# A change to a kernel

A Trainium2 kernel in raw Bass. Each change is traced through the code before it is run; then its result is given, and at the end why.

## The inputs

The reference program's inputs, by name, type and shape:

~~~text
x: float32 [6250, 96]
src: int32 [100000]
dst: int32 [100000]
edge_attr_32: float32 [100000, 32]
edge_weight: float32 [100000]
L0_gnn_mW1: float32 [128, 96]
L0_gnn_mb1: float32 [96]
L0_gnn_mW2: float32 [96, 96]
L0_gnn_mb2: float32 [96]
L0_gnn_gW1: float32 [128, 96]
L0_gnn_gb1: float32 [96]
L0_gnn_gW2: float32 [96, 1]
L0_gnn_gb2: float32 [1]
L0_gnn_uW1: float32 [192, 96]
L0_gnn_ub1: float32 [96]
L0_gnn_uW2: float32 [96, 96]
L0_gnn_ub2: float32 [96]
L0_gnn_ln_g: float32 [96]
L0_gnn_ln_b: float32 [96]
L1_gnn_W: float32 [96, 96]
L1_gnn_b: float32 [96]
~~~

## The kernel

This version passes the check below. Parts that the changes do not touch are left out, as marked.

~~~python
import concourse.bass as bass
from concourse import mybir
from contextlib import ExitStack
P = 128
N, E = 6250, 100000
ND, ED = 96, 32
TG = 8
GE = TG * P
TURNS = -(-E // (2 * GE))
NG = 2 * TURNS
NT = NG * TG
NB = -(-N // P)
NP = NB * P
W = 80
NW = -(-NP // W)
AW = NP + 2 * W
VC = ND + 2
HC = 2 * ND
SLOTS = 8
ROUNDS = NG // SLOTS
LEFT = NG % SLOTS
LAG = 2
LAST = 4
REST = NT - -(-E // P)
WD = 12
HH = -(-NB // 2)
HW = HH * WD
TW = TG * WD
# ... lines 29 to 35 left out
DENSE = [SITES[i] for i in SITE]
KIND = ["B" if (MAKE * d - MAKE) % len(SITE) < MAKE else "P" for d in range(len(SITE))]
NTURN = len(DENSE)
BUILT = [d for d in range(NTURN) if KIND[d] == "B"]
STORED = [d for d in range(NTURN) if KIND[d] == "P"]
# ... lines 41 to 47 stand in the diff
DT0 = len(SITES) * TG
DT = DT0 + NE * TG
CELL_AT = 2
BATCHES = NG - CELL_AT
MADE = (2, 3)
# ... lines 53 to 56 left out
WCH = 26
EPS = 1e-5
ROOT_SEED = float(0x5F3759DF)
def second_pass():
# ... lines 61 to 70 left out
    place = {g: n for n, g in enumerate(order)}
    added = {g: q for q, turn in enumerate(turns) for g in turn}
    parts = []
    for b in [0] + list(range(1, NB, 3)):
        n = 1 if b == 0 else 3
        needs = range(min(2 * (b + n - 1) + 3, NG))
        parts.append((b, n, max(added[g] for g in needs), max(place[g] for g in needs) + 1))
    return turns, place, parts
# ... lines 79 to 82 left out
def gnn_kernel(nc, t, out):
# ... lines 84 to 87 left out
    ds = bass.ds
    x1s_table = nc.dram_tensor("x1s_table", [NP, ND], fp32, kind="Internal").ap()
    x1s_early = nc.dram_tensor("x1s_early", [(DONE_B + 1) * P, ND], fp32, kind="Internal").ap()
    b_table = nc.dram_tensor("b_table", [len(STORED) * P, TG * CELLS], fp32, kind="Internal").ap()
    ctx = ExitStack()
    with ctx:
        def sb(name, shape, dt=fp32):
            return ctx.enter_context(nc.sbuf_tensor(name, shape, dt))
        def sem(name):
            return ctx.enter_context(nc.semaphore(name))
        ident = sb("ident", [P, P])
        before = sb("before", [P, NG])
# ... lines 100 to 136 left out
        wide = sb("wide", [P, NP])
        x_t = wide[0:ND + 1, :]
        x_nat = sb("x_nat", [P, NB, ND])
        x1b = sb("x1b", [P, NB, ND])
        dinv = sb("dinv", [P, NB])
        acc1 = sb("acc1", [VC, AW])
        idx = sb("idx", [P, NT], i32)
        idx_early = sb("idx_early", [P, NE * TG], i32)
        rows = [sb(f"rows{v}", [P, TG, ND]) for v in range(SLOTS)]
        edges_1 = sb("edges_1", [P, 2 * (GE + TG * HC + TG * VC)])
        HID0, VALS0 = 2 * GE, 2 * (GE + TG * HC)
        feat = [edges_1[:, GE * u:GE * (u + 1)] for u in range(2)]
        hid = [edges_1[:, HID0 + TG * HC * u:HID0 + TG * HC * (u + 1)].rearrange("p (k c) -> p k c", k=TG) for u in range(2)]
        vals = [edges_1[:, VALS0 + TG * VC * u:VALS0 + TG * VC * (u + 1)].rearrange("p (k c) -> p k c", k=TG) for u in range(2)]
        unit_b = [a[:, 0:TG * CELLS] for a in (edges_1, wide)]
        hot_place = shared[:, 0:TG * CELLS].rearrange("p (k c) -> p k c", k=2 * TG)
        hot_low = shared[:, TG * CELLS:TG * (CELLS + P)].rearrange("p (k c) -> p k c", k=TG)
        RING = sum(MADE)
        ring_place = shared[:, 0:RING * CELLS].rearrange("p (k c) -> p k c", k=2 * RING)
# ... lines 156 to 162 stand in the diff
        hot = [sb(f"hot{u}", [P, TG, W]) for u in range(2)]
        logit = [sb(f"logit{u}", [P, TG]) for u in range(2)]
        squash = [sb(f"squash{u}", [P, TG]) for u in range(2)]
        prod = sb("prod", [P, TG, ND])
# ... lines 167 to 173 left out
        node8 = shared[0:NG, 4300:4300 + TW].rearrange("p (k j) -> p k j", k=TG)
        node_of = sb("node_of", [TW, NG])
        src_low = sb("src_low", [P, DT])
        cell = sb("cell", [P, DT, 2])
        sum_rows = sb("sum_rows", [TW, ND])
        sum_cols = sb("sum_cols", [ND, TW])
        hot_node = sb("hot_node", [TW, W])
        far_rel = sb("far_rel", [P, TG])
        far_hot = shared[:, 3520:3520 + TG * W].rearrange("p (k w) -> p k w", k=TG)
        agg_t = sb("agg_t", [ND, 3 * P])
        upd_t = sb("upd_t", [ND + 1, 2 * P])
        wsum = sb("wsum", [P, 2 * P])
        h = sb("h", [P, LAST, ND])
        h_g = sb("h_g", [P, LAST, ND])
        h2 = sb("h2", [P, LAST, ND])
# ... lines 189 to 199 stand in the diff
        def psum_pair(name):
            return ctx.enter_context(nc.psum_tensor(name, [P, 2, 512], fp32))
        ps_pair = [psum_pair("ps_xt"), psum_pair("ps_hid")]
        ps_xt = [ps_pair[0][:, k, :] for k in range(2)]
# ... lines 204 to 206 left out
        ps_bt = psum("ps_bt")
        ps_bn = psum("ps_bn")
# ... lines 209 to 240 left out
        s_wsum = sem("s_wsum")
# ... lines 242 to 246 left out
        s_updr = sem("s_updr")
        s_xs = sem("s_xs")
        s_xst = sem("s_xst")
        s_xstc = sem("s_xstc")
        s_xsw = sem("s_xsw")
# ... lines 252 to 291 left out
        def run(eng, step1, step2, end1, usual2, even=None, odd=None, block1_a=None, block1_b=None, close1=None, finish1=None,
                block2_a=None, block2_b=None, close2=None):
            def beside(g):
                lag = even if g % 2 == 0 else odd
                return None if lag is None or g // 2 < lag else g // 2 - lag
            def general(step, first, block_a, block_b, close, finish):
                for v in range(first, SLOTS):
                    step(0, v, False, None)
                with eng.Fori(1, ROUNDS) as k:
                    for v in range(SLOTS):
                        step(k, v, False, None)
                for v in range(LEFT):
                    step(ROUNDS, v, False, None)
                if close is not None:
                    close()
                block_a(0)
                with eng.Fori(1, NB) as b:
                    block_a(b)
                    if block_b is not None:
                        block_b(b - 1)
                if block_b is not None:
                    block_b(NB - 1)
                if finish is not None:
                    finish()
            step1(0, 0, True, None)
            eng.wait_ge(s_steer, 1)
            hard = eng.value_load(steer[0:1, 3 * NG:3 * NG + 1], min_val=0, max_val=NG * NW)
            with eng.If(hard < 1):
                for g in range(1, NG):
                    step1(g // SLOTS, g % SLOTS, True, beside(g))
                end1()
                usual2()
            with eng.Else():
                general(step1, 1, block1_a, block1_b, close1, finish1)
                general(step2, 0, block2_a, block2_b, close2, None)
        def group_rows(k, v):
            last = isinstance(k, int) and SLOTS * k + v == NG - 1
            return 16 * (TG * (k + 1) - (REST if last else 0))
# ... lines 330 to 332 left out
        x1s_view = x1s_table.rearrange("(b p) c -> p b c", p=P)
# ... lines 334 to 342 left out
        def raw_sums(d):
            return ps_pair[stored_at(d) % 2][0:ND, 0, 0:TW]
        WTS = [(w1[:, 0:ND], t["mW1"]), (w1[:, ND:HC], t["gW1"]),
# ... lines 346 to 352 left out
               (w_gcn[:, :], t["W"]), (ln_g[:, :], t["ln_g"]), (ln_b[:, :], t["ln_b"]),
# ... lines 354 to 358 left out
        def _(sp):
            sp.dma_start(idx[:, 0:IDX_FIRST], t["src_t"][:, 0:IDX_FIRST]).then_inc(s_idx[0], 16)
            sp.dma_start(dst_rows[:, :], t["dst_rows"]).then_inc(s_win_in, 16)
            sp.dma_start(feat[0][ND:P, :], edge_view[:, 0, :]).then_inc(s_edge[0], 16)
            for dst, src in WTS[:N_W1]:
                sp.dma_start(dst, src).then_inc(s_w1, 16)
            sp.dma_start(idx[:, IDX_FIRST:NT], t["src_t"][:, IDX_FIRST:NT]).then_inc(s_idx[1], 16)
            sp.dma_start(dst_i[:, :], t["dst_t"]).then_inc(s_dst, 16)
            sp.dma_start(weight[:, :], t["weight_t"]).then_inc(s_dst, 16)
            for dst, src in WTS[N_W1:]:
                sp.dma_start(dst, src).then_inc(s_wts, 16)
            sp.dma_start(feat[1][ND:P, :], edge_view[:, 1, :]).then_inc(s_edge[1], 16)
            sp.dma_start(x_t[:, :], t["x_t"]).then_inc(s_nodes, 16)
            sp.dma_start(x_nat[:, :, :], t["x_nat"].rearrange("(b p) c -> p b c", p=P)).then_inc(s_nodes, 16)
            sp.wait_ge(s_zero, 1)
            sp.dma_start(x1s_early[DONE_B * P:(DONE_B + 1) * P, :], y[:, 0, :]).then_inc(s_zeroed, 16)
            def load(d, h):
                if d < NTURN and KIND[d] == "P":
                    p, half = STORED.index(d), slice(TG * HW * h, TG * HW * (h + 1))
                    sp.dma_start(unit_b[d % 2][:, half], b_table[P * p:P * (p + 1), half]).then_inc(s_loaded[d % 2][h], 16)
            def outputs(q):
                for first, n, ready, _ in PARTS:
                    if ready == q:
                        for m in range(n):
                            sp.wait_ge(s_y, first + m + 1)
                            sp.dma_start(out_view[:, first + m, :], y[:, m, :]).then_inc(s_out, 16)
            def end1():
                for n in range(BATCHES):
                    for i in range(FIRST[n], FIRST[n + 1]):
                        p, k = i // TG, i % TG
# ... lines 389 to 395 stand in the diff
                for i in range(READY):
                    sp.wait_ge(s_stored[i], 16 * (FIRST[BATCHES] // READY))
# ... lines 398 to 406 stand in the diff
                    sp.wait_ge(s_rowsum, q + 1)
                    load(q + 2, 1)
                    outputs(q - 1)
                outputs(NTURN - 1)
            sp.wait_ge(s_steer, 1)
            hard = sp.value_load(steer[0:1, 3 * NG:3 * NG + 1], min_val=0, max_val=NG * NW)
            with sp.If(hard < 1):
                end1()
        @block.gpsimd
        def _(pool):
# ... lines 417 to 422 left out
            def gathers(g, slot, table, rows_sem, n):
                last = g == NG - 1
                for k in range(TG - (REST if last else 0)):
                    nc.gpsimd.indirect_dma_start(
                        out=rows[slot][:, k, :], out_offset=None, in_=table,
# ... lines 428 to 434 left out
            gathers(0, 0, t["x_nat"], s_rows, 0)
            n_const += const(nc.gpsimd.memset(ident[:, :], 0.0))
# ... lines 437 to 439 left out
            n_const += const(nc.gpsimd.iota(win_i[:, :], [[W, NW]], base=0, channel_multiplier=0))
            n_const += const(nc.gpsimd.iota(due_i[:, :], [[0, 1]], base=-P // 2, channel_multiplier=P // 2))
            pool.wait_ge(s_const, n_const)
            n_const += const(nc.gpsimd.affine_select(out=ident[:, :], in_=ident[:, :], compare_op=ALU.not_equal, fill=1.0,
# ... lines 444 to 449 left out
            for g in range(1, NG):
# ... lines 451 to 454 left out
                gathers(g, g % SLOTS, t["x_nat"], s_rows, g % SLOTS)
            pool.wait_ge(s_steer, 1)
            hard = pool.value_load(steer[0:1, 3 * NG:3 * NG + 1], min_val=0, max_val=NG * NW)
            with pool.If(hard < 1):
                pool.wait_ge(s_zeroed, 16)
                pool.wait_ge(s_early, 16 * DONE_B)
                for i in range(NE):
# ... lines 462 to 464 left out
                pool.wait_ge(s_xsw, 16 * NB)
                for i, g in enumerate(GATHERED):
                    if i >= SLOTS:
                        pool.wait_ge(s_acc2, PLACE[GATHERED[i - SLOTS]] + 1)
                    if i >= NE:
                        gathers(g, slot_of(i), x1s_table, s_rows2, i % SLOTS)
            with pool.Else():
                pool.wait_ge(s_xt, NG)
                pool.wait_ge(s_xsw, 16 * NB)
# ... lines 474 to 478 left out
        def _(pe):
            pe.wait_ge(s_const, N_CONST)
            pe.wait_ge(s_spread, 1)
            nc.tensor.matmul(ps_bn[:, 0:3 * NG + 1], ones[0:NG, :], spread[:, :], start=True, stop=True).then_inc(s_bcast, 1)
            pe.wait_ge(s_spread8, 1)
            nc.tensor.matmul(ps_bt[:, 0:DT], ones[0:NG, :], spread8[:, :], start=True, stop=True)
            nc.tensor.transpose(ps_bt[0:TW, DT:DT + NG], flat(node8[:, :, :]), ident[0:NG, 0:NG]).then_inc(s_bcast8, 1)
            def window(g, u, easy, lhs, rws, acc_sem, win_sem, far_hot_sem, far_win_sem):
                wait(pe, acc_sem, g)
                for k in range(TG):
                    mm = nc.tensor.matmul(ps_win[0:rws, 0:W], lhs[:, k, :], hot[u][:, k, :],
                                          start=(k == 0), stop=(k == TG - 1))
                mm.then_inc(win_sem, 1)
                if easy:
                    return
                more = pe.value_load(steer[0:1, ds(NG + g, 1)], min_val=0, max_val=NW - 1)
                with pe.If(more > 0):
                    done = pe.value_load(steer[0:1, ds(2 * NG + g, 1)], min_val=0, max_val=NW * NG)
                    with pe.Fori(1, more + 1) as w:
                        pe.wait_ge(far_hot_sem, done + w)
                        for k in range(TG):
                            mm = nc.tensor.matmul(ps_win[0:rws, 0:W], lhs[:, k, :], far_hot[:, k, :],
                                                  start=(k == 0), stop=(k == TG - 1))
                        mm.then_inc(far_win_sem, 1)
            def window1(g, u, easy):
                pe.wait_ge(s_vals, g + 1)
                window(g, u, easy, vals[u], VC, s_acc, s_win, s_far_hot, s_far_win)
            def transposes(k, v):
# ... lines 507 to 509 left out
                for m in range(TG):
                    mm = nc.tensor.transpose(ps_xt[m // 4][0:ND, P * (m % 4):P * (m % 4 + 1)], rows[v][:, m, :], ident[:, :])
                mm.then_inc(s_xt, 1)
            def step1(k, v, easy, b):
                g, u = SLOTS * k + v, v % 2
# ... lines 515 to 521 stand in the diff
                if building:
                    tile_cells(FIRST[n], 0, n, g)
                for half in range(2):
                    if half == 0:
                        if building and n > 0:
                            pe.wait_ge(s_tile_out, FIRST[n])
                        if isinstance(g, int) and g == 0:
# ... lines 529 to 543 left out
                    late = more or isinstance(g, int) and g >= NG - 2
                    if half == late and not (isinstance(g, int) and g == NG - 1):
# ... lines 546 to 548 left out
                    for also in beside[2 * half:2 * half + 2]:
                        if also is not None:
                            also()
                    if u == 0 and half == 0 and not (isinstance(g, int) and g == 0):
                        window1(g - 2, 0, easy)
                if u == 0 and not (isinstance(g, int) and g == 0):
                    window1(g - 1, 1, easy)
# ... lines 556 to 558 left out
            def tile_cells(i, pair, n, g):
                if i == FIRST[n]:
                    pe.wait_ge(s_tile_hot, n + 1)
                    pe.wait_ge(s_feat, g + 1)
                for m in range(2):
# ... lines 564 to 573 stand in the diff
                    pe.wait_ge(s_wts, WTS_LANDED)
                    pe.wait_ge(s_nodes, 32)
                    pe.wait_ge(s_fill, 1)
                wait(pe, s_xstc, copied)
                nc.tensor.matmul(ps_bt[0:ND, 0:P * n], mw2[:, :], acc1[0:ND + 1, ds(P * b, P * n)],
                                 start=True, stop=True).then_inc(s_agg, n)
            def upd_in(b, n, slot, read):
                pe.wait_ge(s_aggc, b + n)
                nc.tensor.matmul(ps_bt[0:ND, P * n:2 * P * n], uw1x[:, :], x_t[:, ds(P * b, P * n)], start=True, stop=False)
                nc.tensor.matmul(ps_bt[0:ND, P * n:2 * P * n], uw1a[:, :], agg_t[:, 0:P * n],
                                 start=False, stop=True).then_inc(s_upre, n)
                wait(pe, s_updr, read)
                pe.wait_ge(s_wsum, b + n)
                for m in range(n):
                    nc.tensor.matmul(ps_bn[:, VC * (slot + m) + ND:VC * (slot + m) + ND + 1], wsum[ND:VC, P * m:P * (m + 1)],
                                     pick_w[ND:VC, :], start=True, stop=True)
            def upd_out(b, n, slot):
                pe.wait_ge(s_ugelu, b + n)
                for m in range(n):
                    nc.tensor.matmul(ps_bn[:, VC * (slot + m):VC * (slot + m) + ND], upd_t[:, P * m:P * (m + 1)], uw2[:, :],
                                     start=True, stop=True).then_inc(s_upd, 1)
            def block1a(b):
                agg(b, 1, NG, b - 1)
                upd_in(b, 1, 0, b)
                upd_out(b, 1, 0)
# ... lines 599 to 610 left out
            def dense_sums(d, chunks):
                if d == 0 and chunks[0] == 0:
                    pe.wait_ge(s_xs, NB - LAST)
# ... lines 614 to 619 left out
                for c in chunks:
                    if KIND[d] == "P" and c % HH == 0:
                        pe.wait_ge(s_loaded[d % 2][c // HH], 16 * sum(e % 2 == d % 2 for e in STORED if e <= d))
                    if KIND[d] == "B":
                        mm = nc.tensor.matmul(ps_bt[0:TW, 0:ND], unit_b[d % 2][:, TW * c:TW * (c + 1)], x_nat[:, c, :],
                                              start=(c == 0), stop=(c == NB - 1))
                    else:
                        mm = nc.tensor.matmul(raw_sums(d), x_nat[:, c, :],
# ... lines 628 to 630 left out
                if chunks[-1] == NB - 1:
                    mm.then_inc(s_rowsum, 1)
            def close1():
                window1(NG - 2, 0, False)
                window1(NG - 1, 1, False)
# ... lines 636 to 652 stand in the diff
                nc.tensor.transpose(ps_bt[0:ND, 2 * P:3 * P], x_nat[:, b, :] if easy else xs[:, :], ident[:, :]).then_inc(s_xst, 1)
            def step2(k, v, easy, b):
                g, u = SLOTS * k + v, v % 2
                pe.wait_ge(s_rows2[v], group_rows(k, v))
                pe.wait_ge(s_hot2, g + 1)
                window(g, u, easy, rows[v], ND, s_acc2, s_win2[u], s_far_hot2, s_far_win2)
            def block2(b, n=1):
                pe.wait_ge(s_sum2, b + n)
                wait(pe, s_finr, b)
                for m in range(n):
                    nc.tensor.matmul(ps_bn[:, VC * m:VC * m + ND], agg_t[:, P * m:P * (m + 1)], w_gcn[:, :],
# ... lines 664 to 678 left out
            def turn_over(d):
                if KIND[d] == "P":
                    pe.wait_ge(s_raw, STORED.index(d) + 1)
                    wait(pe, s_rowsumc, d)
                    nc.tensor.transpose(ps_bt[0:TW, 0:ND], sum_cols[:, :], ident[0:ND, 0:ND]).then_inc(s_turned, 1)
            def place_sums(d):
# ... lines 685 to 687 left out
                nc.tensor.matmul(ps_win[0:ND, W * col:W * (col + 1)], sum_rows[:, :], hot_node[:, :],
                                 start=True, stop=True).then_inc(s_win3, 1)
            def gathered_sums(i, n, col):
# ... lines 691 to 694 left out
                for k in range(TG):
                    mm = nc.tensor.matmul(ps_win[0:ND, W * col:W * (col + 1)], rows[slot_of(i)][:, k, :], hot[i % 2][:, k, :],
# ... lines 697 to 708 left out
            def early_sums(e):
# ... lines 710 to 712 left out
                for c in range(LATE_B):
                    mm = nc.tensor.matmul(ps_bt[0:TW, ND * e:ND * (e + 1)], early_b[e % 2][:, TW * c:TW * (c + 1)],
                                          x_nat[:, DONE_B + c, :], start=(c == 0), stop=(c == LATE_B - 1))
                mm.then_inc(s_early_sums, 1)
            def early_placed():
                pe.wait_ge(s_early_rows, 1)
                pe.wait_ge(s_early_node, 1)
                for e in range(NE):
                    nc.tensor.matmul(ps_win[0:ND, W * (e + 1):W * (e + 2)], early_rows[:, e, :], early_node[:, e, :],
                                     start=True, stop=True)
            def early_part():
                early_cells(0)
                early_cells(1)
                for e in range(NE):
                    early_sums(e)
                    if e + 2 < NE:
# ... lines 729 to 734 left out
            def usual2():
                for q, turn in enumerate(TURNS2):
# ... lines 737 to 742 left out
                    elif q == 0:
                        pe.wait_ge(s_xs, NB)
                        dense_sums(0, range(NB - LAST, NB))
# ... lines 746 to 753 left out
                        outputs(q - 1)
                        dense_sums(q, range(SUMS_AFTER, NB))
                        if q == NTURN - 1:
                            gathered_of(turn)
# ... lines 758 to 764 stand in the diff
            def copy_rows(g, u):
                act.wait_ge(s_xt, g + 1)
                nc.scalar.activation(feat[u][0:ND, :].rearrange("p (m c) -> p m c", m=2), ps_pair[0][0:ND, :, :], ACT.Copy).then_inc(s_feat, 1)
            def step1(k, v, easy, b):
                g, u = SLOTS * k + v, v % 2
                if isinstance(g, int) and g == 0:
                    copy_rows(0, 0)
                wait(act, s_vals, g - 1)
                beside = spaced([] if b is None else [None, lambda: block1b(b)] if u == 0 else
                                [lambda: copy_sums(b, 1), None, lambda: upd_gelu(b, 1)])
                building = easy and g >= CELL_AT
# ... lines 776 to 779 left out
                for half in range(2):
# ... lines 781 to 785 left out
                    late = more or isinstance(g, int) and g >= NG - 2
                    if half == late and not (isinstance(g, int) and g == NG - 1):
                        copy_rows(g + 1, 1 - u)
                    if half == (0 if isinstance(g, int) and g == NG - 1 else u) and not (isinstance(g, int) and g == 0):
                        squash1(g - 1, 1 - u)
                    for also in beside[2 * half:2 * half + 2]:
                        if also is not None:
# ... lines 793 to 795 left out
                if not (isinstance(g, int) and g >= NG - 2):
                    act.dma_start(feat[u][ND:P, :], edge_view[:, ds(g + 2, 1), :].rearrange("p o c -> p (o c)")).then_inc(s_edge[u], 16)
# ... lines 798 to 800 left out
            def copy_sums(b, n):
                wait(act, s_upd, b)
                act.wait_ge(s_agg, b + n)
                nc.scalar.activation(agg_t[:, 0:P * n], ps_bt[0:ND, 0:P * n], ACT.Copy).then_inc(s_aggc, n)
                nc.scalar.activation(wsum[ND:VC, 0:P * n], acc1[ND:VC, ds(P * b, P * n)], ACT.Copy).then_inc(s_wsum, n)
            def upd_gelu(b, n):
                act.wait_ge(s_upre, b + n)
                nc.scalar.activation(upd_t[0:ND, 0:P * n], ps_bt[0:ND, P * n:2 * P * n], ACT.Gelu).then_inc(s_ugelu, n)
            def block1a(b):
                copy_sums(b, 1)
                upd_gelu(b, 1)
            def tile_copy(i, pair):
                act.wait_ge(s_tile_cells, i + 1)
                wait(act, s_stored[i % READY], 16 * (i // READY))
                nc.scalar.activation(ready_b[i % READY].rearrange("p (m x) -> p m x", m=2),
                                     ps_pair[pair][:, :, 0:HW], ACT.Copy).then_inc(s_tile_out, 1)
            def cells2(d, k):
                act.wait_ge(s_cells, TG * BUILT.index(d) + k + 1)
                nc.scalar.activation(unit_b[d % 2].rearrange("p (h c k j) -> p h c k j", h=2, k=TG, j=WD)[:, :, :, k, :],
                                     ps_pair[pair_of(d, k)][:, :, 0:HW].rearrange("p h (c j) -> p h c j", j=WD),
                                     ACT.Copy).then_inc(s_cellc, 1)
            def close1():
                squash1(NG - 1, 1)
            def end1():
                squash1(NG - 1, 1)
                copy_sums(NB - 2, 2)
# ... lines 827 to 838 stand in the diff
                act.dma_start(x1s_view[:, ds(b, 1), :], x_nat[:, ds(b, 1), :] if easy else xs[:, :].rearrange("p (o c) -> p o c", o=1)).then_inc(s_xsw, 16)
                act.wait_ge(s_xst, b + 1)
                nc.scalar.activation(acc1[0:ND, ds(P * b, P)], ps_bt[0:ND, 2 * P:3 * P], ACT.Copy).then_inc(s_xstc, 1)
            def step2(k, v, easy, b):
                pass
            def block2(b, added, n=1):
                act.wait_ge(s_acc2, added)
                wait(act, s_fin, b)
                nc.scalar.activation(agg_t[:, 0:P * n], acc1[0:ND, ds(P * b, P * n)], ACT.Copy).then_inc(s_sum2, n)
            def block2b(b):
                b = at(act, b)
                act.wait_ge(s_y, b + 1)
                act.dma_start(out_view[:, ds(b, 1), :], y[:, 0:1, :]).then_inc(s_out, 16)
# ... lines 852 to 855 left out
            def rows_done(d):
# ... lines 857 to 861 left out
                nc.scalar.activation(sum_rows[:, :], ps_bt[0:TW, 0:ND], ACT.Copy).then_inc(s_rowsumc, 1)
# ... lines 863 to 865 left out
            def dense2(d):
# ... lines 867 to 876 left out
                else:
# ... lines 878 to 881 left out
                    nc.scalar.activation(sum_cols[:, :], raw_sums(d), ACT.Copy).then_inc(s_raw, 1)
            def early_part():
                for e in range(NE):
                    act.wait_ge(s_early_cells, 2 * e + 2)
                    wait(act, s_early_sums, e - 1)
                    for m in range(2):
                        half = ps_pair[e % 2][:, m, 0:TG // 2 * LATE_C].rearrange("p (k c j) -> p c k j", k=TG // 2, j=WD)
                        made = early_b[e % 2].rearrange("p (c m k j) -> p c m k j", m=2, k=TG // 2, j=WD)[:, :, m, :, :]
                        done = nc.scalar.activation(made, half, ACT.Copy)
                    done.then_inc(s_early_out, 1)
                act.wait_ge(s_early_sums, NE)
                nc.scalar.activation(early_rows, ps_bt[0:TW, 0:NE * ND].rearrange("p (e c) -> p e c", e=NE), ACT.Copy).then_inc(s_early_rows, 1)
            def usual2():
                for q in range(NTURN):
                    dense2(q)
                    if q == FIRST_BUILT:
# ... lines 898 to 904 stand in the diff
        def _(dve):
            nc.vector.memset(b1_split[:, :, :], 0.0)
            nc.vector.memset(rin[:, :], 1.0)
            nc.vector.memset(chosen[:, :], 0.0)
# ... lines 909 to 932 left out
            link(nc.vector.tensor_tensor(chosen[:, :], chosen[:, :], ident[0:NG, 0:NG], ALU.mult))
# ... lines 934 to 939 left out
            nc.vector.tensor_scalar(spread[:, 0:NG], ident[0:NG, 0:NG], lo[:, :], None, ALU.mult)
            nc.vector.tensor_scalar(spread[:, NG:2 * NG], ident[0:NG, 0:NG], extra[:, :], None, ALU.mult)
# ... lines 942 to 950 left out
            for m, r in enumerate(STARTS):
                nc.vector.tensor_tensor(at_sites(spread8)[:, :, m, :],
                                        own(ident[0:NG, 0:NG])[:, :, r:r + 1].to_broadcast([NG, rows_of, TG]),
                                        lo8[:, :].rearrange("p (o k) -> p o k", o=1).to_broadcast([NG, rows_of, TG]), ALU.mult)
            for e, g in enumerate(EARLY):
                nc.vector.tensor_scalar(of_early(spread8, e), lo8[:, :], ident[0:NG, g:g + 1], None, ALU.mult)
# ... lines 957 to 960 left out
            nc.vector.tensor_copy(steer[0:1, :], ps_bn[0:1, 0:3 * NG + 1])
            link(nc.vector.tensor_copy(lo_all[:, :], ps_bn[:, 0:NG]))
# ... lines 963 to 969 left out
            for k in range(3):
                link(nc.vector.tensor_copy(b1_hi[:, :, :], rest[:, :, :]))
                link(nc.vector.tensor_scalar(b1_part[:, :, :], b1_hi[:, :, :], ident[0:3, k:k + 1], None, ALU.mult))
# ... lines 973 to 979 left out
            nc.vector.memset(step[:, 0:1], 0.0).then_inc(s_bias, 1)
# ... lines 981 to 983 left out
            nc.vector.memset(step[:, 1:2], 0.0).then_inc(s_steer, 1)
# ... lines 985 to 1011 left out
            nc.vector.tensor_scalar(cell[:, DT0:DT, 1:2], cell[:, DT0:DT, 0:1], float(-DONE_B * WD), None, ALU.add).then_inc(s_bcast8, 1)
            def over_window(ap):
                return ap.rearrange("p (k o) -> p k o", o=1).to_broadcast([P, TG, W])
            def one_hot(place, rel):
                return nc.vector.tensor_tensor(
                    place[:, :, :], over_window(rel),
                    places_ps[:, 0:W].rearrange("p (o w) -> p o w", o=1).to_broadcast([P, TG, W]), ALU.is_equal)
            def weigh_hot(place, g, easy):
                if easy:
                    by = weight_ps[:, TG * (g % WCH):TG * (g % WCH + 1)]
                else:
                    by = weight[:, ds(TG * g, TG)]
                return nc.vector.tensor_tensor(place[:, :, :], place[:, :, :], over_window(by), ALU.mult)
            def take_window(acc, rws, g, u, easy, win_sem, win_count, acc_sem, far_hot_sem, far_win_sem, weigh):
                first_node = dve.value_load(steer[0:1, ds(g, 1)], min_val=0, max_val=NP - 1)
                nc.vector.drain()
                dve.wait_ge(win_sem, win_count)
                added = nc.vector.tensor_tensor(acc[0:rws, ds(first_node, W)], acc[0:rws, ds(first_node, W)],
                                                ps_win[0:rws, 0:W], ALU.add)
                if easy:
                    added.then_inc(acc_sem, 1)
                    return
                more = dve.value_load(steer[0:1, ds(NG + g, 1)], min_val=0, max_val=NW - 1)
                with dve.If(more > 0):
                    done = dve.value_load(steer[0:1, ds(2 * NG + g, 1)], min_val=0, max_val=NW * NG)
                    with dve.Fori(1, more + 1) as w:
                        nc.vector.drain()
                        nc.vector.tensor_scalar(far_rel[:, :], dst_rel[:, ds(TG * g, TG)], win_off[:, ds(w, 1)], None,
# ... lines 1040 to 1048 left out
                        node = nc.s_assert_within(dve.snap(first_node + w * W), 0, AW - W)
                        nc.vector.tensor_tensor(acc[0:rws, ds(node, W)], acc[0:rws, ds(node, W)],
                                                ps_win[0:rws, 0:W], ALU.add)
                nc.vector.drain()
                nc.vector.memset(far_rel[:, 0:1], 0.0).then_inc(acc_sem, 1)
            def rsqrt(n):
                v, r, s = rin[:, 0:n], root[:, 0:n], step[:, 0:n]
# ... lines 1056 to 1067 left out
            def window1(g, u, easy):
                take_window(acc1, VC, g, u, easy, s_win, g + 1, s_acc, s_far_hot, s_far_win, False)
# ... lines 1070 to 1076 left out
            def step1(k, v, easy, b):
                g, u = SLOTS * k + v, v % 2
                if u == 0 and not (isinstance(g, int) and g == 0):
                    gate1(g - 1, 1)
                if not (isinstance(g, int) and g < 2):
                    window1(g - 2, u, easy)
                one_hot(hot[u], dst_rel[:, ds(TG * g, TG)])
                nc.vector.tensor_tensor(vals[u][:, :, ND + 1:VC], column(weight[:, ds(TG * g, TG)]),
# ... lines 1085 to 1092 stand in the diff
                nc.vector.tensor_tensor(prod[:, :, :], hid[u][:, :, ND:HC],
                                        gw2_ps.rearrange("p (o c) -> p o c", o=1).to_broadcast([P, TG, ND]), ALU.mult)
                nc.vector.drain()
                nc.vector.tensor_reduce(logit[u][:, :], prod[:, :, :], AX, ALU.add).then_inc(s_logit, 1)
                if easy and CELL_AT < g + 2 < NG:
                    tile_hots(g + 2 - CELL_AT)
            def hots(d, ks, low, place):
# ... lines 1100 to 1105 left out
                return nc.vector.tensor_tensor(place, cells.to_broadcast(shape),
# ... lines 1107 to 1121 left out
            def early_nodes():
                for e, g in enumerate(EARLY):
                    last = nc.vector.tensor_scalar(early_node[:, e, :], places_ps[0:TW, 0:W], node_of[:, g:g + 1], None, ALU.is_equal)
                last.then_inc(s_early_node, 1)
            def tile_hots(n):
# ... lines 1127 to 1129 left out
                for p in range(tiles[0] // TG, tiles[-1] // TG + 1):
                    ks = [i % TG for i in tiles if i // TG == p]
                    r = (TG * p + ks[0]) % RING
                    last = hots(STORED[p], ks, ring_low[:, r:r + len(ks), :], ring_place[:, 2 * r:2 * (r + len(ks)), :])
                last.then_inc(s_tile_hot, 1)
            def dense2(d, m):
# ... lines 1136 to 1141 left out
                if i == 1:
                    dve.wait_ge(s_early_cells, 2 * NE)
                hots(d, ks, hot_low[:, ks[0]:ks[-1] + 1, :], hot_place[:, 2 * ks[0]:2 * ks[-1] + 2, :]).then_inc(s_hot_d, 1)
            def close1(easy=False):
                gate1(NG - 1, 1)
# ... lines 1147 to 1153 stand in the diff
                for m in range(n_b):
                    nc.vector.bn_stats(stats[:, n_a + m, :], h2[:, m, :])
                if n_a:
                    these = ds(firsts[0], n_a)
# ... lines 1158 to 1164 stand in the diff
                                            ALU.max).then_inc(s_updr, n_a)
                    nc.vector.tensor_tensor(x1b[:, these, :], x_nat[:, these, :],
                                            ln_b[:, :].rearrange("p (o c) -> p o c", o=1).to_broadcast([P, n_a, ND]), ALU.add)
                nc.vector.drain()
                for m in range(n_a):
                    nc.vector.bn_stats(stats[:, m, :], h[:, m, :])
                nc.vector.drain()
                for m in range(n):
                    nc.vector.bn_aggr(mv[:, m, :], stats[:, m, :])
                nc.vector.drain()
                nc.vector.tensor_scalar(column(rin[:, 0:n]), mv[:, 0:n, 1:2], EPS, None, ALU.add)
                for m in range(n_a):
# ... lines 1177 to 1182 stand in the diff
                    if not easy:
                        wait(dve, s_xst, b)
                        wait(dve, s_xsw, 16 * b)
                    nc.vector.tensor_scalar(row(x_nat, b) if easy else xs[:, :], h2_c[:, m, :], root_b, dinv[:, ds(b, 1)], ALU.mult,
                                            ALU.mult).then_inc(s_xs, 1)
                for m, b in enumerate(seconds):
# ... lines 1189 to 1194 stand in the diff
            def block1a(b, easy=True):
                block1([b], [] if isinstance(b, int) and b == 0 else [b - 1], easy)
            def finish1():
                block1([], [NB - 1], False)
            def end1():
# ... lines 1200 to 1206 stand in the diff
                if isinstance(g, int) and g == 0:
                    dve.wait_ge(s_xstc, NB)
                    dve.wait_ge(s_zeroed, 16)
                one_hot(hot[u], dst_rel[:, ds(TG * g, TG)])
                nc.vector.drain()
                weigh_hot(hot[u], g, False).then_inc(s_hot2, 1)
                if not (isinstance(g, int) and g == 0):
                    take_window(acc1, ND, g - 1, 1 - u, easy, s_win2[1 - u], SLOTS // 2 * k + v // 2 + u, s_acc2, s_far_hot2, s_far_win2, True)
            def close2(easy=False):
                take_window(acc1, ND, NG - 1, 1, easy, s_win2[1], TURNS, s_acc2, s_far_hot2, s_far_win2, True)
            def node2(d):
                nc.vector.tensor_scalar(hot_node[:, :], places_ps[0:TW, 0:W], node_of[:, DENSE[d]:DENSE[d] + 1], None,
                                        ALU.is_equal).then_inc(s_hot_n, 1)
            def gathered2(i, g):
                if i == 0 or g // WCH != GATHERED[i - 1] // WCH:
                    nc.vector.drain()
                    these = weight[:, TG * WCH * (g // WCH):min(NT, TG * WCH * (g // WCH + 1))]
                    nc.vector.tensor_copy(weight_ps[:, 0:these.shape[1]], these)
# ... lines 1225 to 1229 left out
            def usual2():
                dve.wait_ge(s_zeroed, 16)
                for q, turn in enumerate(TURNS2):
                    node2(q)
                    if q == 0:
                        dense2(FIRST_BUILT, 1)
                        for e in range(NE):
# ... lines 1237 to 1250 left out
                    if q == FIRST_BUILT:
                        dve.wait_ge(s_win3, PLACE[turn[-1]] + 1)
                        for e, g in enumerate(EARLY):
                            node = first_node(g)
                            nc.vector.drain()
                            nc.vector.tensor_tensor(acc1[0:ND, ds(node, W)], acc1[0:ND, ds(node, W)],
                                                    ps_win[0:ND, W * (e + 1):W * (e + 2)], ALU.add)
                    nc.vector.drain()
                    for col, g in enumerate(turn):
                        if col:
                            nc.vector.drain()
                        else:
                            if q == 0:
                                dve.wait_ge(s_xstc, NB)
                            dve.wait_ge(s_win3, PLACE[turn[-1]] + 1)
                        node = nodes[col]
                        nc.vector.tensor_tensor(acc1[0:ND, ds(node, W)], acc1[0:ND, ds(node, W)], ps_win[0:ND, W * col:W * (col + 1)],
# ... lines 1268 to 1271 left out
            def block2(blocks):
                n = len(blocks)
                nc.vector.drain()
                for m, b in enumerate(blocks):
                    if m == 0:
                        dve.wait_ge(s_fin, blocks[-1] + 1)
                    nc.vector.scalar_tensor_tensor(h[:, m, :], ps_bn[:, VC * m:VC * m + ND], dinv[:, ds(b, 1)],
                                                   x1b[:, ds(b, 1), :].rearrange("p o c -> p (o c)"),
# ... lines 1280 to 1336 left out
~~~

## The check

Each version is built for the chip and then run in the instruction-level simulator with its race detector on. The run must end, and the outputs must be finite and agree with the reference within bounds. A version can fail by a data race, a semaphore race, a deadlock, NaN or inf, wrong values, a read of memory that it has not written, or a refusal by the build. The simulator fills memory that was never written with NaN and refuses most reads of bytes that still belong to an earlier tile.

## Change 1, to the kernel above

~~~diff
--- before.py
+++ after.py
@@ -41,7 +41,7 @@
 FIRST_BUILT = BUILT[0]
 EARLY = (1, 4, 6, 7)
 NE = len(EARLY)
-DONE_B = 43
+DONE_B = 41
 LATE_B = NB - DONE_B
 LATE_C = LATE_B * WD
 GATHERED = list(EARLY) + [g for g in range(NG) if g not in DENSE and g not in EARLY]
@@ -156,7 +156,8 @@
         ring_low = shared[:, RING * CELLS:RING * (CELLS + P)].rearrange("p (k c) -> p k c", k=RING)
         early_place = shared[:, 0:TG * LATE_C].rearrange("p (k c) -> p k c", k=TG)
         SPARE = TG * CELLS
-        early_b = [wide[:, SPARE + LATE_B * TW * i:SPARE + LATE_B * TW * (i + 1)] for i in range(2)]
+        BESIDE = SPARE + NE * (ND + W)
+        early_b = [edges_1[:, BESIDE:BESIDE + LATE_B * TW], wide[:, SPARE:SPARE + LATE_B * TW]]
         early_rows = edges_1[0:TW, SPARE:SPARE + NE * ND].rearrange("p (e c) -> p e c", e=NE)
         early_node = edges_1[0:TW, SPARE + NE * ND:SPARE + NE * (ND + W)].rearrange("p (e w) -> p e w", e=NE)
         ready_b = [shared[:, RING * (CELLS + P) + CELLS * i:RING * (CELLS + P) + CELLS * (i + 1)] for i in range(READY)]
@@ -189,11 +190,11 @@
         h2_c = sb("h2_c", [P, LAST, ND])
         xs = sb("xs", [P, ND])
         y = sb("y", [P, 3, ND])
-        stats = sb("stats", [P, LAST + 1, 6])
-        mv = sb("mv", [P, LAST + 1, 2])
-        rin = sb("rin", [P, 2 * LAST + 1])
-        root = sb("root", [P, 2 * LAST + 1])
-        step = sb("step", [P, 2 * LAST + 1])
+        stats = sb("stats", [P, LAST + 2, 6])
+        mv = sb("mv", [P, LAST + 2, 2])
+        rin = sb("rin", [P, 2 * LAST + 2])
+        root = sb("root", [P, 2 * LAST + 2])
+        step = sb("step", [P, 2 * LAST + 2])
         deg = sb("deg", [P, LAST])
         def psum(name):
             return ctx.enter_context(nc.psum_tensor(name, [P, 512], fp32))
@@ -389,7 +390,7 @@
                         sp.wait_ge(s_tile_out, i + 1)
                         sp.dma_start(b_table[P * p:P * (p + 1), :].rearrange("p (h k x) -> p h k x", h=2, k=TG)[:, :, k, :],
                                      ready_b[i % READY].rearrange("p (h x) -> p h x", h=2)).then_inc(s_stored[i % READY], 16)
-                    b = n // 2 - LAG - 1
+                    b = n // 2 - LAG - 5
                     if n % 2 == 0 and 0 <= b < DONE_B:
                         sp.wait_ge(s_xs, b + 1)
                         sp.dma_start(x1s_early[P * b:P * (b + 1), :], x_nat[:, b, :]).then_inc(s_early, 16)
@@ -398,9 +399,9 @@
                 sp.wait_ge(s_win, NG)
                 load(0, 0)
                 load(0, 1)
-                for m in range(1, LAST, 2):
-                    sp.wait_ge(s_xs, NB - LAST + m + 1)
-                    sp.dma_start(x1s_view[:, NB - LAST + m, :], x_nat[:, NB - LAST + m, :]).then_inc(s_xsw, 16)
+                for b in range(NB - 2 * LAST + 1, NB, 2):
+                    sp.wait_ge(s_xs, b + 1)
+                    sp.dma_start(x1s_view[:, b, :], x_nat[:, b, :]).then_inc(s_xsw, 16)
                 for q in range(NTURN):
                     sp.wait_ge(s_rowhalf, q + 1)
                     load(q + 2, 0)
@@ -515,7 +516,7 @@
                 if isinstance(g, int) and g == 0:
                     transposes(0, 0)
                 beside = spaced([] if b is None else [None, lambda: block1b(b)] if u == 0 else
-                                [lambda: agg(b, 1, 2 * b + 3, b - 2), None, lambda: upd_in(b, 1, *place(b)), lambda: upd_out(b, 1, place(b)[0])])
+                                [lambda: agg(b, 1, 2 * b + 3, b - LAST - 1), None, lambda: upd_in(b, 1, *place(b)), lambda: upd_out(b, 1, place(b)[0])])
                 building = easy and g >= CELL_AT
                 n = g - CELL_AT if building else None
                 more = building and FIRST[n + 1] - FIRST[n] == 3
@@ -564,10 +565,8 @@
                     mm = nc.tensor.matmul(ps_pair[pair][:, m, 0:HW], ring_low[:, i % RING, :], ring_place[:, 2 * (i % RING) + m, :],
                                           start=True, stop=True)
                 mm.then_inc(s_tile_cells, 1)
-            def place(b):
-                if isinstance(b, int) and b > NB - LAST:
-                    return b - (NB - LAST), NB - LAST
-                return 0, b
+            def place(b, n=1):
+                return (b - (NB - LAST)) % LAST, b + n - LAST
             def agg(b, n, added, copied):
                 pe.wait_ge(s_acc, added)
                 if isinstance(b, int) and b == 0:
@@ -636,17 +635,19 @@
             def end1():
                 window1(NG - 2, 0, True)
                 window1(NG - 1, 1, True)
-                agg(NB - 2, 2, NG, NB - LAST - 1)
-                upd_in(NB - 2, 2, *place(NB - 2))
+                agg(NB - 2, 2, NG, NB - 2 * LAST)
+                upd_in(NB - 2, 2, *place(NB - 2, 2))
                 upd_out(NB - 2, 2, place(NB - 2)[0])
                 for k in range(TG // 2):
                     cells2(FIRST_BUILT, k)
-                block1b(NB - LAST - 1)
+                turned_blocks(NB - 2 * LAST)
                 dense_sums(0, range(0, NB - LAST))
-                pe.wait_ge(s_xstc, NB - LAST)
-                pe.wait_ge(s_xs, NB)
+                turned_blocks(NB - LAST)
+            def turned_blocks(b):
+                pe.wait_ge(s_xstc, b)
+                pe.wait_ge(s_xs, b + LAST)
                 for m in range(LAST):
-                    nc.tensor.transpose(ps_bt[0:ND, P * m:P * (m + 1)], x_nat[:, NB - LAST + m, :], ident[:, :]).then_inc(s_xst, 1)
+                    nc.tensor.transpose(ps_bt[0:ND, P * m:P * (m + 1)], x_nat[:, b + m, :], ident[:, :]).then_inc(s_xst, 1)
             def block1b(b, easy=True):
                 wait(pe, s_xstc, b)
                 pe.wait_ge(s_xs, b + 1)
@@ -758,7 +759,7 @@
                 turn_over(NTURN - 1)
                 place_sums(NTURN - 1)
                 outputs(NTURN - 1)
-            run(pe, step1, step2, end1, usual2, even=LAG + 3, odd=LAG, block1_a=block1a, block1_b=lambda b: block1b(b, False),
+            run(pe, step1, step2, end1, usual2, even=LAG + 6, odd=LAG, block1_a=block1a, block1_b=lambda b: block1b(b, False),
                 close1=close1, block2_a=block2)
         @block.scalar
         def _(act):
@@ -827,12 +828,12 @@
                 upd_gelu(NB - 2, 2)
                 for k in range(TG // 2):
                     cells2(FIRST_BUILT, k)
-                block1b(NB - LAST - 1)
-                for m in range(0, LAST, 2):
-                    act.wait_ge(s_xs, NB - LAST + m + 1)
-                    act.dma_start(x1s_view[:, NB - LAST + m, :], x_nat[:, NB - LAST + m, :]).then_inc(s_xsw, 16)
-                act.wait_ge(s_xst, NB)
-                nc.scalar.activation(acc1[0:ND, P * (NB - LAST):P * NB], ps_bt[0:ND, 0:P * LAST], ACT.Copy).then_inc(s_xstc, LAST)
+                for b in (NB - 2 * LAST, NB - LAST):
+                    for m in range(0, LAST, 2):
+                        act.wait_ge(s_xs, b + m + 1)
+                        act.dma_start(x1s_view[:, b + m, :], x_nat[:, b + m, :]).then_inc(s_xsw, 16)
+                    act.wait_ge(s_xst, b + LAST)
+                    nc.scalar.activation(acc1[0:ND, P * b:P * (b + LAST)], ps_bt[0:ND, 0:P * LAST], ACT.Copy).then_inc(s_xstc, LAST)
             def block1b(b, easy=True):
                 b = at(act, b)
                 act.wait_ge(s_xs, b + 1)
@@ -898,7 +899,7 @@
                         early_part()
                 turned(NTURN - 1)
                 outputs(NTURN - 1)
-            run(act, step1, step2, end1, usual2, even=LAG + 3, odd=LAG, block1_a=block1a, block1_b=lambda b: block1b(b, False),
+            run(act, step1, step2, end1, usual2, even=LAG + 6, odd=LAG, block1_a=block1a, block1_b=lambda b: block1b(b, False),
                 close1=close1, block2_a=lambda b: block2(b, NG), block2_b=block2b)
             act.wait_ge(s_out, 16 * NB)
         @block.vector
@@ -1085,8 +1086,8 @@
                                         column(places_ps[:, 0:1]).to_broadcast([P, TG, 1]), ALU.add)
                 if u == 1:
                     gate1(g - 1, 0)
-                if b is not None and not (isinstance(b, int) and b == NB - LAST):
-                    block1a(b)
+                if b is not None:
+                    pair1(b)
                 if easy and g + 1 == CELL_AT:
                     tile_hots(0)
                 dve.wait_ge(s_gelu, 2 * g + 2)
@@ -1147,7 +1148,16 @@
                 window1(NG - 2, 0, easy)
                 window1(NG - 1, 1, easy)
             def block1(firsts, seconds, easy=True):
-                row = lambda a, b: a[:, ds(b, 1), :].rearrange("p o c -> p (o c)")
+                block1_sums(firsts, seconds, easy)
+                block1_rows(firsts, seconds, easy)
+            def pair1(b):
+                if b == 0:
+                    block1([0], [])
+                elif b % 2 == 0:
+                    block1_sums([b - 1, b], [0] if b == 2 else [b - 3, b - 2], True)
+                elif b > 1:
+                    block1_rows([b - 2, b - 1], [0] if b == 3 else [b - 4, b - 3], True)
+            def block1_sums(firsts, seconds, easy):
                 n_a, n_b = len(firsts), len(seconds)
                 n = n_a + n_b
                 nc.vector.drain()
@@ -1158,7 +1168,8 @@
                     if isinstance(firsts[0], int) and firsts[0] == 0:
                         dve.wait_ge(s_nodes, 32)
                     dve.wait_ge(s_upd, firsts[-1] + 1)
-                    sums = ps_bn[:, 0:VC * n_a].rearrange("p (m c) -> p m c", c=VC)
+                    slot = (firsts[0] - (NB - LAST)) % LAST if easy else 0
+                    sums = ps_bn[:, VC * slot:VC * (slot + n_a)].rearrange("p (m c) -> p m c", c=VC)
                     nc.vector.tensor_tensor(h[:, 0:n_a, :], x_nat[:, these, :], sums[:, :, 0:ND], ALU.add)
                     nc.vector.tensor_scalar(column(deg[:, 0:n_a]), sums[:, :, ND:ND + 1], 1.0, 0.0, ALU.add, ALU.is_gt)
                     nc.vector.tensor_scalar(column(rin[:, n:n + n_a]), sums[:, :, ND:ND + 1], 1.0, 1e-30, ALU.add,
@@ -1177,6 +1188,9 @@
                     nc.vector.scalar_tensor_tensor(h_g[:, m, :], h[:, m, :], mv[:, m, 0:1], ln_g[:, :], ALU.subtract, ALU.mult)
                 for m in range(n_b):
                     nc.vector.tensor_scalar(h2_c[:, m, :], h2[:, m, :], mv[:, n_a + m, 0:1], None, ALU.subtract)
+            def block1_rows(firsts, seconds, easy):
+                row = lambda a, b: a[:, ds(b, 1), :].rearrange("p o c -> p (o c)")
+                n_a, n = len(firsts), len(firsts) + len(seconds)
                 rsqrt(n + n_a)
                 for m, b in enumerate(seconds):
                     root_b = root[:, n_a + m:n_a + m + 1]
@@ -1189,6 +1203,7 @@
                     root_b = root[:, n_a + m:n_a + m + 1]
                     nc.vector.scalar_tensor_tensor(row(x1b, b), h2_c[:, m, :], root_b, b_gcn[:, :], ALU.mult, ALU.add)
                 if n_a:
+                    these = ds(firsts[0], n_a)
                     nc.vector.tensor_tensor(dinv[:, these], root[:, n:n + n_a], deg[:, 0:n_a], ALU.mult)
                 for m, b in enumerate(firsts):
                     nc.vector.scalar_tensor_tensor(h2[:, m, :], h_g[:, m, :], root[:, m:m + 1], row(x1b, b), ALU.mult, ALU.add)
@@ -1200,7 +1215,7 @@
                 close1(True)
                 dense2(FIRST_BUILT, 0)
                 last = list(range(NB - LAST, NB))
-                block1(last, [NB - LAST - 1])
+                block1(last, [NB - LAST - 2, NB - LAST - 1])
                 block1([], last)
             def step2(k, v, easy, b):
                 g, u = SLOTS * k + v, v % 2
~~~

### Trace

1. Hunks, in order:
- `DONE_B` 43→41. This sets LATE_B=8, LATE_C=96 and the size of x1s_early.
- `early_b[0]` moves to edges_1; `early_b[1]` starts at wide 4800.
- stats/mv grow to 6 rows; rin/root/step grow to 10.
- SP: x1s_early stores lag by 5 instead of 1; the end stores every second block from 42.
- PE `agg`: copied is b-5.
- `place`: four ps_bn slots, read count b+n-4.
- PE end: two `turned_blocks` of four.
- PE and ACT even lag 5→8; ACT end stores and copies in two groups.
- DVE: `pair1`, with block1 split into sums and rows; the slot is computed; end1 takes seconds [43,44].

2. Constants: NG=98, NB=49, TW=96, HW=300. From tile width 2*HW, CELLS=600 and SPARE=4800. edges_1 has 2*(1024+1536+784)=6688 columns. BESIDE=4800+4*176=5504, and early_b[0] ends at 5504+768=6272, inside. early_b[1] ends at 5568 of 6272. One half in PSUM is 4*96=384 floats, under 512. All fit.

3. Does early_b[0] hit live vals (5120..6688)? ACT writes it after `act.wait_ge(s_early_cells, 2 * e + 2)`, which PE raises in `usual2`, after `window1(NG - 1, 1, True)`. Matmuls complete in program order, and PE had waited for s_vals. That orders it. early_node (5184..5504) ends exactly where early_b[0] begins.

4. SP early stores: n is even, up to 94, so b=94//2-7=40 at most. That makes 41 stores, and Pool waits for `16 * DONE_B` = 16*41. Counts match.

5. Block schedule. PE at odd g handles b=g//2-2, so the last is 46 at g=97, then 47 and 48 in end1. `block1b` at even g: g//2-8, last 40 at g=96. Then turned_blocks(41) and turned_blocks(45) bring s_xst to 49. s_xsw: ACT 0..40 (41), ACT 41,43,45,47 (4), SP 42,44,46,48 (4), total 49. Complete.

6. DVE `run` arguments are left out; the old exclusion of b == 45 implies a lag of 3, with parity unseen. pair1: 0 → block1([0]); 1 → nothing; 2 → sums([1,2],[0]); 3 → rows of the same; 4 → sums([3,4],[1,2]); 44 → sums([43,44],[41,42]); 45 → rows. end1: firsts 45..48 with seconds [43,44]: 6 stats rows, and rin needs 6+4=10. Sizes fit. h2[0:2] is written in rows at 3 and read in sums at 4, after the opening drain. dinv[43,44] is written at 45 and read in end1. `row` and `these` exist in rows where used. The rsqrt body is partly left out; it also directly followed the rin, h_g and h2_c writes before, and the split adds no closer neighbour.

7. Deadlock? xs of block b is made at DVE index b+4 (odd b) or b+3 (even b), at g at most 2b+15; PE needs it at 2b+16, and SP at batch n=2b+14, which is g=2b+16. upd_in(b) waits for s_updr b-3: for 47, `b + n - LAST`=45, reached by sums([43,44]) during the loop. In end1, DVE waits s_upd 49, raised before PE's turned_blocks(41) wait for s_xs 45. No cycle appears. Negative counts also occurred before (b-2 at b=0), so `wait` accepts them.

8. Slots: (b-45)%4 gives 3 for b=0, 0 and 1 for [1,2], 2 and 3 for [3,4], 0 and 1 for [5,6], and 0..3 for 45..48. DVE uses the same formula on firsts[0]. Reuse of a slot by block b waits until b-4 has been read. No slot is overwritten early.

9. But do different slots share a bank? All four lie in ps_bn: 4*98=392 floats of one 2 KiB bank, on all 128 partitions. The Trainium skill's PSUM page says that a TensorE write and a VectorE read of the same bank and quadrant collide even at disjoint columns. The old `return 0, b` made PE wait until every earlier block had been read. The new wait is b-3. Is there another ordering?

10. Trip: DVE sums([1,2]) is at index 2, so g=10 or 11, and reads ps_bn[0:196] after s_upd >= 3. PE raises s_upd to 3 at g=9. Block 3 comes at PE g=11: `wait(pe, s_updr, read)` with read=0 holds nothing, then the pick_w matmul writes ps_bn column 98*2+96=292. Its other waits:
- s_aggc 4 and s_wsum 4: ACT copy_sums(3), whose visible waits are s_upd >= 3 and s_agg >= 4.
- agg(3): s_acc >= 9, which DVE raises in `window1(g - 2, ...)` of step 10, before that step's pair1. copied=-2.
- PE window 9 at g=10: s_vals 10 and s_acc 9, both raised before pair1 in DVE step 10.
- tile_cells at g=11: s_tile_hot >= 10, raised at the end of DVE step 9.

None lies after the DVE read.

11. Could ACT carry the order? In odd step 11, squash1(10) runs in half 1 and presumably needs s_logit from the end of DVE step 10. If pair1 is on even steps, that orders upd_out (through upd_gelu in beside[2]). But upd_in's pick_w matmul needs only copy_sums, in beside[0] of half 0, before squash1. If pair1 is on odd steps, upd_out is unordered too. PE lines 529-543 and `spaced` are left out; the printed lines show no wait that closes this.

12. A middle trip repeats it: DVE sums([21,22]) reads slots 0 and 1 at g=50 or 51, while PE writes block 23 (slot 2) at g=51 with read=20, reached when [19,20] were read. The same pair can overlap. At the end, block 45 is PE g=95 with read=42, while sums([43,44]) is at g=94 or 95 and begins from s_updr=43. Again unordered.

13. Is the bank rule one this kernel observes? agg(b) writes ps_bt[0:128], while the ACT transpose copy reads ps_bt[256:384]. The columns are disjoint, yet agg waits for `copied`, kept exact in the diff (block1b at b-6, copied b-5). Every ps_bt reader is fenced by bank, as block2's ps_bn is by `s_finr`. Only the new ps_bn slots drop that fence.

14. Ranking: the sizes, counts and deadlock checks close. The remaining fault is the ps_bn write of block b+1 by PE beside the DVE read of pair [b-1,b], first for block 3 against [1,2]. The race is expected to be reported as a PSUM bank conflict; the doubt is an unseen wait, or a detector that looks at bytes only.

Verdict before the run: it fails with a data race (chance of passing: 35 in 100).

### Result

The version failed with a data race.

~~~text
PsumBankConflict: PSUM bank conflict (core 0): PE WRITE(ps_bn) and the earlier DVE READ(ps_bn) both use PSUM bank 7, partitions 0-31, and nothing orders them: the earlier instruction is DVE instruction #180 and engine PE is only synchronized with DVE instructions through #175.
Prior Instruction I-21847 : DVE TensorScalarPtr out=[dt.float32@rin_set+1:[[10, 128], [1, 1]]] in=[dt.float32@ps_bn_set+390:[[512, 128], [1, 1]], 1, 0.000000000000000000000000000001] op0=AluOpType.add reverse0=False op1=AluOpType.max reverse1=False apply_transpose=False is_tensor_scalar_addr=False is_scalar_tensor_tensor=False is_tensor_tensor_scan=False negate_second_output=False  update:S[s_updr]++1
Current Instruction I-7606 :  PE Matmult wait:S[s_wsum]>=2 out=[dt.float32@ps_bn_set+96:[[512, 128], [1, 1]]] in=[dt.float32@pick_w_set+96:[[1, 2], [1, 1]], dt.float32@wsum_set+24576:[[256, 2], [1, 128]]] start_tensor_calc=True stop_tensor_calc=True tile_size=(32, 128) tile_position=(96, 0) 
~~~

## Trying a fix

Step 9 found this fault. In the message, DVE reads block 0's slot 3 at `ps_bn` column 390; PE, at `s_wsum` 2, writes block 1's slot 0 at column 96. Every pair needs its `s_updr` fence back, capped at 45 for the last four blocks.

~~~diff
--- before.py
+++ after.py
@@ -566,6 +566,6 @@
                                           start=True, stop=True)
                 mm.then_inc(s_tile_cells, 1)
-            def place(b, n=1):
-                return (b - (NB - LAST)) % LAST, b + n - LAST
+            def place(b):
+                return (b - (NB - LAST)) % LAST, min(b - 1 + b % 2, NB - LAST)
             def agg(b, n, added, copied):
                 pe.wait_ge(s_acc, added)
@@ -637,5 +637,5 @@
                 window1(NG - 1, 1, True)
                 agg(NB - 2, 2, NG, NB - 2 * LAST)
-                upd_in(NB - 2, 2, *place(NB - 2, 2))
+                upd_in(NB - 2, 2, *place(NB - 2))
                 upd_out(NB - 2, 2, place(NB - 2)[0])
                 for k in range(TG // 2):
~~~

Odd blocks now wait for all earlier reads, and even blocks for all earlier pairs, so no `ps_bn` write meets a DVE read of another slot. For odd b the wait equals the old count b, reached in the same DVE index b-1; the cap at 45 avoids a deadlock in the last four. The remaining risk is a second fault behind the first, in the moved early buffers or the split rows, whose code is partly left out. Chance of passing: 78 in 100.

The patched version passed the check.

The run confirms the cure: each group is written once all earlier groups are read. It was not run on a chip. PE gives up writing the next block while DVE still reads a pair; the four slots and split stay. The forecast's "Odd blocks now wait for all earlier reads" and "the wait equals the old count b" are false for block 47, which waits for 45. `pair1` prints the DVE index b-1; the step g that it falls on rests on left-out `run` arguments.

## Why change 1 failed

The deciding rule is order per bank and quadrant, not per byte, as the Trainium skill's PSUM page gives it: a TensorE write that overlaps a VectorE read there raises `PSUM_COLLISION` even at disjoint columns, and the read mostly gets wrong data. Before the change, `return 0, b` made PE wait until every earlier block had been read. A chip would be harmed whenever the two overlap (not run).

The trace in hindsight. The forecast was right, by the right cause. Steps 9 and 10 decided it. Step 14 is false in "first for block 3 against [1,2]": the same formula already gives -2 for block 1, and the message shows block 1 against block 0. The later trips recount correctly (292, read=0, 20, 42), but no run showed them. Step 13's "Every ps_bt reader is fenced by bank" rests partly on left-out lines, as do step 11's s_logit wait and step 6's lag of 3. The first result settles step 14's doubt: the checker orders by bank, and no unseen wait closes the gap between block 1 and block 0. The patched version passed with that gap closed.

To carry over. When a change rotates PSUM slots inside one bank and loosens the wait to slot reuse, check that every TensorE write is still ordered, before or after, against every VectorE or ScalarE access to the same bank and quadrant, starting with the first two blocks, where the count may be zero or negative.
